# Layer-norm inverse standard deviation moved from ScalarE and a VectorE reciprocal to VectorE arithmetic alone, with fewer activation-table loads

A Trainium2 kernel in raw Bass, reviewed for correctness before it was run.

## The reference

~~~python
import numpy as np
import jax
import jax.numpy as jnp
def _softmax(x, axis=-1):
    return jax.nn.softmax(x, axis=axis)
def _gelu(x):
    return jax.nn.gelu(x, approximate=True)
def _silu(x):
    return jax.nn.silu(x)
def _sigmoid(x):
    return jax.nn.sigmoid(x)
def _layernorm(x, axis=-1, eps=1e-05):
    m = jnp.mean(x, axis=axis, keepdims=True)
    v = jnp.var(x, axis=axis, keepdims=True)
    return (x - m) / jnp.sqrt(v + eps)
def _scatter_add(tgt, idx, src, axis=0):
    return tgt.at[idx].add(src)
def _segment_sum(src, seg, n):
    return jax.ops.segment_sum(src, seg, n)
kernel_name = 'mk_hybrid_d1_jaxref_r4_d95e26'
def setup_inputs(seed: int=0):
    np.random.seed(seed)
    _w = jnp.asarray
    def _L0_attn_a_setup():
        import jax, jax.numpy as jnp
        import numpy as np
        HEAD_NUM = 16
        NEG_BIG = 1000000.0
        key = jax.random.key(seed)
        ks = jax.random.split(key, 5)
        E = 256
        B, S = (1, 1024)
        x = jax.random.normal(ks[0], (B, S, E), dtype=jnp.float32)
        W1 = jax.random.normal(ks[1], (E, 3 * E), dtype=jnp.float32) * (1.0 / np.sqrt(E))
        b1 = jax.random.normal(ks[2], (3 * E,), dtype=jnp.float32) * 0.02
        Wp = jax.random.normal(ks[3], (E, E), dtype=jnp.float32) * (1.0 / np.sqrt(E))
        bp = jax.random.normal(ks[4], (E,), dtype=jnp.float32) * 0.02
        return {'x': x, 'W1': W1, 'b1': b1, 'Wp': Wp, 'bp': bp}
    _L0_attn_a_in = _L0_attn_a_setup()
    def _L0_attn_b_setup():
        import jax, jax.numpy as jnp
        import numpy as np
        B, L, D, H, W = (2, 256, 256, 16, 64)
        DH = D // H
        key = jax.random.key(seed)
        ks = jax.random.split(key, 7)
        scale = 0.02
        return {'x': jax.random.normal(ks[0], (B, L, D), dtype=jnp.float32), 'Wq': jax.random.normal(ks[1], (D, D), dtype=jnp.float32) * scale, 'Wk': jax.random.normal(ks[2], (D, D), dtype=jnp.float32) * scale, 'Wv': jax.random.normal(ks[3], (D, D), dtype=jnp.float32) * scale, 'Wo': jax.random.normal(ks[4], (D, D), dtype=jnp.float32) * scale, 'last_k_init': jax.random.normal(ks[5], (W - 1, H, DH), dtype=jnp.float32), 'last_v_init': jax.random.normal(ks[6], (W - 1, H, DH), dtype=jnp.float32)}
    _L0_attn_b_in = _L0_attn_b_setup()
    def _L0_ffn_setup():
        import jax, jax.numpy as jnp
        import numpy as np
        DIM = 256
        HIDDEN = 768
        SCALE = 1.0 / 127.0
        def _dequant(w_int, dtype):
            return w_int.astype(dtype) * jnp.asarray(SCALE, dtype)
        key = jax.random.key(seed)
        k_x, k_g, k_u, k_d = jax.random.split(key, 4)
        x = jax.random.normal(k_x, (4, 512, DIM), dtype=jnp.float32)
        w_gate = jax.random.randint(k_g, (HIDDEN, DIM), -127, 128, dtype=jnp.int32)
        w_up = jax.random.randint(k_u, (HIDDEN, DIM), -127, 128, dtype=jnp.int32)
        w_down = jax.random.randint(k_d, (DIM, HIDDEN), -127, 128, dtype=jnp.int32)
        return {'x': x, 'w_gate': w_gate, 'w_up': w_up, 'w_down': w_down}
    _L0_ffn_in = _L0_ffn_setup()
    _d = {'L0_attn_a_x': _L0_attn_a_in['x'], 'L0_attn_a_W1': _L0_attn_a_in['W1'], 'L0_attn_a_b1': _L0_attn_a_in['b1'], 'L0_attn_a_Wp': _L0_attn_a_in['Wp'], 'L0_attn_a_bp': _L0_attn_a_in['bp'], 'L0_attn_b_Wq': _L0_attn_b_in['Wq'], 'L0_attn_b_Wk': _L0_attn_b_in['Wk'], 'L0_attn_b_Wv': _L0_attn_b_in['Wv'], 'L0_attn_b_Wo': _L0_attn_b_in['Wo'], 'L0_attn_b_last_k_init': _L0_attn_b_in['last_k_init'], 'L0_attn_b_last_v_init': _L0_attn_b_in['last_v_init'], 'L0_ffn_w_gate': _L0_ffn_in['w_gate'], 'L0_ffn_w_up': _L0_ffn_in['w_up'], 'L0_ffn_w_down': _L0_ffn_in['w_down']}
    _x0 = _d['L0_attn_a_x']
    _d['L0_attn_a_x'] = jax.random.normal(jax.random.fold_in(jax.random.key(seed), 1), (4, 1024, 256), dtype=_x0.dtype)
    del _x0
    return _d
def reference(L0_attn_a_x, L0_attn_a_W1, L0_attn_a_b1, L0_attn_a_Wp, L0_attn_a_bp, L0_attn_b_Wq, L0_attn_b_Wk, L0_attn_b_Wv, L0_attn_b_Wo, L0_attn_b_last_k_init, L0_attn_b_last_v_init, L0_ffn_w_gate, L0_ffn_w_up, L0_ffn_w_down):
    def _L0_attn_a_ref(x, W1, b1, Wp, bp):
        import jax, jax.numpy as jnp
        import numpy as np
        HEAD_NUM = 16
        NEG_BIG = 1000000.0
        B, S, E = x.shape
        H = HEAD_NUM
        d = E // H
        dk = jnp.asarray(d, x.dtype) ** 0.5
        h = x @ W1 + b1
        h = jnp.swapaxes(h.reshape(B, S, H, 3 * d), 1, 2)
        q, k, v = (h[..., :d], h[..., d:2 * d], h[..., 2 * d:])
        w = jnp.einsum('bhqd,bhkd->bhqk', q, k) / dk
        mask = jnp.tril(jnp.ones((S, S), dtype=x.dtype))
        w = jax.nn.softmax(w * mask - (1.0 - mask) * NEG_BIG, axis=-1)
        a = jnp.einsum('bhqk,bhkd->bhqd', w, v)
        a = jnp.swapaxes(a, 1, 2).reshape(B, S, E)
        return a @ Wp + bp
    def _L0_attn_b_ref(x, Wq, Wk, Wv, Wo, last_k_init, last_v_init):
        import jax, jax.numpy as jnp
        import numpy as np
        B, L, D, H, W = (2, 256, 256, 16, 64)
        DH = D // H
        b, l, d = x.shape
        w1, h, dh = last_k_init.shape
        w = w1 + 1
        q = (x @ Wq.T).reshape(b, l, h, dh)
        k = (x @ Wk.T).reshape(b, l, h, dh)
        v = (x @ Wv.T).reshape(b, l, h, dh)
        last_k = jnp.broadcast_to(last_k_init[None], (b, w1, h, dh))
        last_v = jnp.broadcast_to(last_v_init[None], (b, w1, h, dh))
        k_pad = jnp.concatenate([last_k, k], axis=1)
        v_pad = jnp.concatenate([last_v, v], axis=1)
        idx = jnp.arange(l)[:, None] + jnp.arange(w)[None, :]
        k_win = k_pad[:, idx]
        v_win = v_pad[:, idx]
        scores = jnp.einsum('blhd,blwhd->blwh', q, k_win) * dh ** (-0.5)
        attn = jax.nn.softmax(scores, axis=2)
        out = jnp.einsum('blwh,blwhd->blhd', attn, v_win).reshape(b, l, d)
        return out @ Wo.T
    def _L0_ffn_ref(x, w_gate, w_up, w_down):
        import jax, jax.numpy as jnp
        import numpy as np
        DIM = 256
        HIDDEN = 768
        SCALE = 1.0 / 127.0
        def _dequant(w_int, dtype):
            return w_int.astype(dtype) * jnp.asarray(SCALE, dtype)
        wg = _dequant(w_gate, x.dtype)
        wu = _dequant(w_up, x.dtype)
        wd = _dequant(w_down, x.dtype)
        gate = jnp.einsum('bsd,hd->bsh', x, wg)
        up = jnp.einsum('bsd,hd->bsh', x, wu)
        h = jax.nn.silu(gate) * up
        return jnp.einsum('bsh,dh->bsd', h, wd)
    x = L0_attn_a_x
    x = x + _L0_attn_a_ref(_layernorm(x, axis=-1), L0_attn_a_W1, L0_attn_a_b1, L0_attn_a_Wp, L0_attn_a_bp)
    x = x + _L0_ffn_ref(_layernorm(x, axis=-1), L0_ffn_w_gate, L0_ffn_w_up, L0_ffn_w_down)
    x = x + _L0_attn_b_ref(_layernorm(x, axis=-1), L0_attn_b_Wq, L0_attn_b_Wk, L0_attn_b_Wv, L0_attn_b_Wo, L0_attn_b_last_k_init, L0_attn_b_last_v_init)
    x = x + _L0_ffn_ref(_layernorm(x, axis=-1), L0_ffn_w_gate, L0_ffn_w_up, L0_ffn_w_down)
    return x
_drawn_inputs = setup_inputs
def setup_inputs(seed=0):
    import zlib
    import numpy as np
    out = dict(_drawn_inputs(seed))
    spreads = {}
    factors = {'L0_attn_b_Wq': 52.493,
     'L0_attn_b_Wk': 64.0,
     'L0_attn_b_Wv': 64.0,
     'L0_attn_b_Wo': 50.801,
     'L0_attn_b_last_k_init': 64.0,
     'L0_attn_b_last_v_init': 64.0}
    for name, (base, spread) in spreads.items():
        noise = np.random.default_rng([zlib.crc32(name.encode()), seed]).standard_normal(out[name].shape)
        drawn = base * np.exp(spread * noise) if base else spread * noise
        out[name] = jnp.asarray(drawn.astype(out[name].dtype))
    for name, factor in factors.items():
        out[name] = (out[name] * factor).astype(out[name].dtype)
    return out
~~~

## The kernel before

This version passed the check below.

Parts that the change does not touch are left out, as marked.

~~~python
from contextlib import ExitStack
import numpy as np
import concourse.bass as bass
from concourse import mybir
P = 128
B, S, E = 4, 1024, 256
HEADS, DH = 16, 16
GROUPS, HG = 4, 4
W = 64
HIDDEN = 768
NT = S // P
HALF = S // 2
KPAD = W + S + W
SP_ROWS = 6 * DH
MAX_ROWS = SP_ROWS + 2
Q_PART = (0, 1, 0, 1, 2, 0)
K_PART = (0, 0, 1, 1, 0, 2)
M_HID = HIDDEN // P
EPS = 1e-5
QSCALE = 0.25
DEQUANT = float(np.float32(1.0 / 127.0))
MASKED = -1.0e30
RING = 3
V_FIRST = 4
ALU = mybir.AluOpType
ACT = mybir.ActivationFunctionType
AX = mybir.AxisListType
# ... lines 28 to 31 left out
class Plan:
    def __init__(self, causal):
# ... lines 34 to 47 left out
        self.slot = {e: (n + 2) % RING for n, e in enumerate(self.ring)}
        self.before = {e: self.ring[n - RING] if n >= RING else None for n, e in enumerate(self.ring)}
    def units(self, tile, width):
        per = 4 if width <= 256 else 2 if width <= 512 else 1
# ... lines 52 to 60 left out
    def order(self, lead):
# ... lines 62 to 84 left out
        def flush(now, force=lambda e: False):
            nonlocal pe, dve, act
            while later:
                later.sort(key=lambda x: x[0])
                n = next((n for n, (at, e) in enumerate(later) if at <= now or force(e)), None)
                if n is None:
                    return
                at, e = later.pop(n)
# ... lines 93 to 180 left out
PLANS = (Plan(True), Plan(False)) * B
def running(counts):
    return [sum(counts[:n]) for n in range(len(counts) + 1)]
A_BASE = running([GROUPS * p.n_a for p in PLANS])
B_BASE = running([GROUPS * p.n_b for p in PLANS])
V_BASE = running([GROUPS * p.n_j for p in PLANS])
MASKED_BASE = running([GROUPS * p.n_j if p.causal else 0 for p in PLANS])
VT = (NT, NT + 1) * B
VT_BASE = running(VT)
LAYERS = 2 * B
COPIED, NORMED = 2 * GROUPS - 2, 2 * GROUPS
GU_SLOT = (0, 2, 0, 2, 1, 0, 2, 1, 0, 2, 1, 0)
def layers_kernel(nc, x, att_a, att_b, b_qk, b_v, wp_a, wp_b, b_p, w_gu, w_dn, k_init, v_init, out):
    img_qkv = [nc.dram_tensor(f"img_qkv{a}", [P, 3072], F32, kind="Internal").ap() for a in range(2)]
    img_wp = [nc.dram_tensor(f"img_wp{a}", [P, 1024], F32, kind="Internal").ap() for a in range(2)]
    img_gu = nc.dram_tensor("img_gu", [P, 6144], F32, kind="Internal").ap()
    ones_dram = nc.dram_tensor("ones_dram", [2, HEADS * KPAD], BF16, kind="Internal").ap()
    with ExitStack() as ctx:
# ... lines 199 to 209 left out
        def sem(name):
            return ctx.enter_context(nc.semaphore(name))
        ring = ctx.enter_context(nc.psum_tensor("ring", [P, RING, 2, 512], F32))
        opsum = ctx.enter_context(nc.psum_tensor("opsum", [P, 2, 512], F32))
        X = sb("X", [P, NT, E], F32)
# ... lines 215 to 240 left out
        V = sb("V", [P, NT + 1, HEADS, DH, 2], F32)
# ... lines 242 to 257 left out
        bias_qk = sb("bias_qk", [P, 4], F32)
        bias_q4 = sb("bias_q4", [P, 4], F32)
        v_pre = sb("v_pre", [W, E], F32)
        k_pre = sb("k_pre", [P, 2, 3, W], BF16)
        stats = sb("stats", [P, NT, 6], F32)
        mv = sb("mv", [P, NT, 2], F32)
        std = sb("std", [P, NT], F32)
        rstd = sb("rstd", [P, NT], F32)
        sums = sb("sums", [P, 2, 16], F32)
        rsum = sb("rsum", [P, 2, 16], F32)
        table = sb("table", [P, 9], F32)
        second = sb("second", [P, 2], F32)
        wide = sb("wide", [1, 1], I32)
        k_raw = at("k_raw", r_p, [P, 2, W], F32)
        k_res = at("k_res", r_p + 1024, [P, 2, 2, W], F32)
        mask_f = at("mask_f", r_p + 4096, [P, 3, P + W], F32)
        ones_b = at("ones_b", r_p + 8192, [P, 2, 144], BF16)
        bv_col = at("bv_col", r_p + 9216, [P, 2], F32)
        bv_all = at("bv_all", r_p + 9344, [P, 2, P], F32)
        s_small = sem("small_loaded")
        s_raw = [sem(f"raw_loaded{n}") for n in range(6)]
        s_first = sem("weights_first_part")
        s_split = sem("weights_split")
        s_img = [sem("image_stored0"), sem("image_stored1")]
        s_pool = sem("pool_setup")
        s_bias = sem("value_bias_projected")
        s_wide = sem("second_part_of_gate_and_up")
        s_wide_dn = sem("second_part_of_down")
        s_dve = sem("dve_setup")
        s_ones = sem("ones_stored")
        arrived = sem("engines_arrived")
        go_on = {n: sem(f"go_on_{n}") for n in ("pool", "dve", "act", "pe")}
        out_stored = sem("out_stored")
        names = {}
        for n in ("x_in qkv_in wp_in gu_in ones_in kpads stats_done aggr_done std_done rstd_done xn_done "
                  "turned xhi_done xlo_done qk_ready qk_evac part_hi part_rest part_mid part_lo stack0 stack1 stack2 "
                  "v_ready v_done masked direct a_ready a_max t_ready peak_hi peak_done peak_rows "
                  "b_ready exp_done pv_done o_copied sums_out0 sums_out1 rsum_done rsum_back0 rsum_back1 "
                  "bcast_done on_f on_hi_done on_lo_done packed0 packed1 x_bias proj_ready res_done "
                  "gu_ready gate_done hid_done h_hi_done h_lo_done table_in").split():
            names[n] = sem(n)
        (x_in, qkv_in, wp_in, gu_in, ones_in, kpads, stats_done, aggr_done, std_done, rstd_done, xn_done,
         turned, xhi_done, xlo_done, qk_ready, qk_evac, part_hi, part_rest, part_mid, part_lo, stack0, stack1, stack2,
         v_ready, v_done, masked, direct, a_ready, a_max, t_ready, peak_hi, peak_done, peak_rows,
         b_ready, exp_done, pv_done, o_copied, sums_out0, sums_out1, rsum_done, rsum_back0, rsum_back1,
         bcast_done, on_f, on_hi_done, on_lo_done, packed0, packed1, x_bias, proj_ready, res_done,
         gu_ready, gate_done, hid_done, h_hi_done, h_lo_done, table_in) = names.values()
        stack_in = (stack0, stack1, stack2)
        sums_out = (sums_out0, sums_out1)
        rsum_back = (rsum_back0, rsum_back1)
        packed = (packed0, packed1)
        weights = [(w_gu, 2 * 2 * HIDDEN, True), (att_a, 2 * 768, False), (att_b, 2 * 768, False),
                   (w_dn, M_HID * 256, True), (wp_a, 2 * 256, False), (wp_b, 2 * 256, False)]
        block = ctx.enter_context(nc.Block())
        next_x = range(1, LAYERS - 1, 2)
        def set_up(eng, go):
            eng.sem_inc(arrived, 1)
            eng.wait_ge(go, 1)
            eng.sem_clear(go)
        def split_at(n):
            i, width = n % 2, weights[n][1]
            if n == 3:
                return (raw[n][:].rearrange("p (m c) -> p m c", m=M_HID),
                        w_dn_sb[:, :, 0:256], w_dn_sb[:, :, 256:512])
            return raw[n][:], st_hi[i][:, 0:width], st_lo[i][:, 0:width]
        def stored_before(n):
            return 64 * len([m for m in range(n % 2, n, 2) if m != 3])
        def flat(slot):
            return ring[:, slot, :, :].rearrange("p a c -> p (a c)")
        def heads_of(slot, unit, width):
            return flat(slot).rearrange("p (h c) -> p h c", c=unit[3])[:, 0:unit[2], 0:width]
        def part_of(n):
            heads, h, which = n // 4, n // 2 % 2, n % 2
            if which == 0:
                return q_part[:, heads, :, HALF * h:HALF * h + HALF]
            return k_part[:, heads, :, cols(h)]
# ... lines 334 to 337 left out
        def cols(h):
            return slice(W + HALF * h, W + HALF * h + HALF)
        @block.gpsimd
        def _(pool):
            pool.memset(ident[:], 0.0).then_inc(s_pool, 1)
            pool.memset(mask_f[:], MASKED).then_inc(s_pool, 1)
            pool.wait_ge(s_pool, 1)
            pool.affine_select(out=ident[:], in_=ident[:], compare_op=ALU.not_equal, fill=1.0, base=0,
                               pattern=[[-1, P]], channel_multiplier=1).then_inc(s_pool, 1)
            pool.wait_ge(s_pool, 3)
            pool.affine_select(out=mask_f[:, 0, 0:P], in_=mask_f[:, 0, 0:P], compare_op=ALU.is_gt, fill=0.0,
                               base=0, pattern=[[1, P]], channel_multiplier=-1).then_inc(s_pool, 1)
            for n, lo in ((1, 1), (2, 0)):
                m = mask_f[:, n, :]
                pool.affine_select(out=m, in_=m, compare_op=ALU.is_gt, fill=0.0, base=lo,
                                   pattern=[[-1, P + W]], channel_multiplier=1).then_inc(s_pool, 1)
            pool.wait_ge(s_pool, 6)
            for n, lo in ((1, 1), (2, 0)):
                m = mask_f[:, n, :]
                pool.affine_select(out=m, in_=m, compare_op=ALU.is_ge, fill=MASKED, base=lo + W - 1,
                                   pattern=[[-1, P + W]], channel_multiplier=1).then_inc(s_pool, 1)
            pool.memset(ones_b[:], 1.0).then_inc(s_pool, 1)
# ... lines 360 to 366 left out
            for a in range(LAYERS):
# ... lines 368 to 373 left out
                if causal:
                    pool.wait_ge(x_in, 8 * a + 16)
                    pool.wait_ge(out_stored, 16 * a)
                    pool.tensor_tensor(X[:], x_next[:], bias_p[:, None, :].to_broadcast([P, NT, E]),
                                       ALU.add).then_inc(x_bias, 1)
                    pool.wait_ge(x_bias, a + 1)
                    pool.memset(onf[:], 0.0).then_inc(x_bias, 1)
                plan = PLANS[a]
                for e in plan.events:
                    kind, g, k = e
                    if kind == "H":
                        pool.wait_ge(on_hi_done, NORMED * a + plan.nth[e] + 1)
                        o = normed(g)[:, k, :]
                        pool.tensor_tensor(o.bitcast(F32R), o, o_hi[:, k, :].bitcast(F32),
                                           ALU.subtract).then_inc(on_lo_done, 1)
                    elif causal and kind == "B" and k + 1 in plan.b_upto:
                        j = plan.b_units[k][0]
                        pool.wait_ge(exp_done, B_BASE[a] + g * plan.n_b + k + 1)
                        block = probs[:, (g * plan.n_j + j) % 2, :, 0:P]
                        pool.affine_select(out=block, in_=block, compare_op=ALU.is_ge, fill=0.0, base=0,
                                           pattern=[[0, HG], [1, P]],
                                           channel_multiplier=-1).then_inc(masked, 1)
                if causal:
                    pool.wait_ge(pv_done, V_BASE[a + 1])
                    pool.tensor_copy(k_part[:, :, :, 0:W], k_pre[:]).then_inc(kpads, 1)
                    pool.memset(k_part[:, :, :, W + S:], 0.0).then_inc(kpads, 1)
                for k in range(12):
                    n, m = divmod(k, M_HID)
                    pool.wait_ge(h_hi_done, 12 * a + k + 1)
                    c = slice(HALF * n, HALF * n + HALF)
                    pool.tensor_tensor(h_lo[:, m, c], hid[:, k % 2, :], h_hi[:, m, c].bitcast(F32),
                                       ALU.subtract).then_inc(h_lo_done, 1)
        @block.vector
        def _(dve):
            def stats_of(n, t):
                src = x_next if n % 4 == 3 else X
                if n % 4 < 3:
                    dve.wait_ge(res_done, NT * n + t + 1)
                dve.bn_stats(stats[:, t, :], src[:, t, :]).then_inc(stats_done, 1)
                dve.wait_ge(stats_done, NT * (n + 1) + t + 1)
                dve.bn_aggr(mv[:, t, :], stats[:, t, :]).then_inc(aggr_done, 1)
            def scale(n, h):
                src = x_next if n % 4 == 3 else X
                base = n + 1
                dve.wait_ge(std_done, 2 * base + h + 1)
                dve.reciprocal(rstd[:, 4 * h:4 * h + 4], std[:, 4 * h:4 * h + 4]).then_inc(rstd_done, 1)
                dve.wait_ge(rstd_done, 2 * base + h + 1)
                if 2 * base + h:
                    dve.wait_ge(turned, 2 * base + h)
                for t in range(4 * h, 4 * h + 4):
                    dve.tensor_scalar(xn[:, t % 4, :], src[:, t, :], mv[:, t, 0:1], rstd[:, t:t + 1],
                                      ALU.subtract, ALU.mult).then_inc(xn_done, 1)
            def second_part(h, base):
                dve.wait_ge(xhi_done, 2 * base + h + 1)
                dve.tensor_tensor(xt_lo[:, :, cols(h)], ring[:, h, :, :], xt_hi[:, :, cols(h)].bitcast(F32),
                                  ALU.subtract).then_inc(xlo_done, 1)
            def residual(n, t, psum):
                dve.wait_ge(proj_ready, NT * n + t + 1)
                dve.tensor_tensor(X[:, t, :], X[:, t, :], psum[:, 0:E], ALU.add).then_inc(res_done, 1)
            def parts(a, n):
                dve.wait_ge(part_hi, 8 * a + n + 1)
                if n >= 4:
                    dve.wait_ge(part_lo, 8 * a + n - 3)
                part = part_of(n)
                dve.tensor_tensor(rest[:, n % 4, :], t32[:, n % 2, :], part[:, 0, :],
                                  ALU.subtract).then_inc(part_rest, 1)
                dve.wait_ge(part_rest, 8 * a + n + 1)
                dve.tensor_copy(part[:, 1, :], rest[:, n % 4, :]).then_inc(part_mid, 1)
            def attention(a):
                plan = PLANS[a]
                for e in plan.events:
                    kind, g, k = e
                    if kind == "Q":
                        if not plan.causal and (g, k) == (0, 1):
                            second_part(1, 2 * a)
                        for which in range(2):
                            parts(a, 4 * g + 2 * k + which)
                    elif kind == "A":
                        i, h, heads, _ = unit = plan.a_units[k]
                        dve.wait_ge(a_ready, A_BASE[a] + g * plan.n_a + k + 1)
                        dve.tensor_reduce(peak[:, g % 2, :].rearrange("p (h i) -> p h i", i=NT)[:, h:h + heads, i],
                                          heads_of(plan.slot[e], unit, plan.a_width(i)),
                                          AX.X, ALU.max).then_inc(a_max, 1)
                    elif kind == "T":
# ... lines 458 to 461 left out
                        src = ring[0:32, plan.slot[e], 0, 0:P]
                        dve.tensor_scalar(peak_b[:, 0, :], src, -1.0, None, ALU.mult).then_inc(peak_hi, 1)
                        dve.wait_ge(peak_hi, n + 1)
                        dve.scalar_tensor_tensor(out=peak_b[:, 1, :], in0=src, scalar=-1.0,
                                                 in1=peak_b[:, 0, :], op0=ALU.mult,
                                                 op1=ALU.subtract).then_inc(peak_done, 1)
                    elif kind == "R":
                        dve.wait_ge(sums_out[k], 16 * ((GROUPS - 1) * a + g + 1))
                        dve.reciprocal(rsum[:, k, :], sums[:, k, :]).then_inc(rsum_done, 1)
                    elif kind == "M":
                        dve.wait_ge(rsum_back[k], 16 * ((GROUPS - 1) * a + g + 1))
                        dve.stream_shuffle(onf[:, k, :], onf[:, k, :], [0] * 32).then_inc(bcast_done, 1)
                        dve.wait_ge(bcast_done, NORMED * a + plan.nth[e] + 1)
                        dve.tensor_tensor(onf[:, k, :], osb[:, k, :], onf[:, k, :], ALU.mult).then_inc(on_f, 1)
                    elif kind == "D":
                        dve.wait_ge(pv_done, V_BASE[a] + plan.n_j * g + plan.last[k] + 1)
                        dve.wait_ge(on_f, NORMED * a + plan.nth["M", g - 1, k] + 1)
                        dve.stream_shuffle(osb[:, k, :], opsum[:, k, :], [1] * 32).then_inc(bcast_done, 1)
                        dve.wait_ge(bcast_done, NORMED * a + plan.nth[e] + 1)
                        dve.reciprocal(osb[:, k, :], osb[:, k, :]).then_inc(direct, 1)
                        dve.wait_ge(direct, 2 * a + k + 1)
                        dve.tensor_tensor(osb[:, k, :], opsum[:, k, :], osb[:, k, :], ALU.mult).then_inc(on_f, 1)
                    elif kind == "O":
                        if plan.causal and k == 0:
# ... lines 486 to 495 left out
            def ffn(a):
                n = 2 * a + 1
                for k in range(12):
# ... lines 499 to 501 left out
                    dve.scalar_tensor_tensor(out=hid[:, k % 2, :], in0=ring[:, GU_SLOT[k], 1, :],
                                             scalar=DEQUANT * DEQUANT, in1=gate[:, k % 2, :],
                                             op0=ALU.mult, op1=ALU.mult).then_inc(hid_done, 1)
                    if k == 1:
                        second_part(1, 2 * a + 1)
# ... lines 507 to 510 left out
                    if a in next_x and k >= 8:
                        if k == 8:
                            dve.wait_ge(x_in, 8 * a + 24)
                        stats_of(n, 2 * (k - 8))
                        stats_of(n, 2 * (k - 8) + 1)
# ... lines 516 to 538 left out
            def stats_first():
                dve.wait_ge(x_in, 16)
                for t in range(NT):
                    dve.bn_stats(stats[:, t, :], x_next[:, t, :]).then_inc(stats_done, 1)
                    dve.wait_ge(stats_done, t + 1)
                    dve.bn_aggr(mv[:, t, :], stats[:, t, :]).then_inc(aggr_done, 1)
            stats_first()
            for n, (_, _, ints) in enumerate(weights):
# ... lines 547 to 557 left out
                if n == 0:
                    scale(-1, 0)
                    dve.wait_ge(s_small, 16 * 6)
                    dve.tensor_copy(bv_all[:], bv_col[:, :, None].to_broadcast([P, 2, P])).then_inc(s_bias, 1)
                elif n == 1:
                    second_part(0, 0)
# ... lines 564 to 571 left out
            dve.wait_ge(s_wide, 4)
            dve.tensor_scalar(wide[:], second[0:1, 1:2], 0.0, None, ALU.is_gt).then_inc(s_wide, 1)
            dve.wait_ge(s_wide, 5)
            dve.wait_ge(s_pool, 15)
# ... lines 576 to 578 left out
            dve.tensor_copy(mask_b[:], mask_f[:, 2, :]).then_inc(s_split, 1)
            for m in range(4):
                dve.tensor_scalar(bias_q4[:, m:m + 1], bias_qk[:, m:m + 1], (QSCALE, 1.0)[m % 2], None,
                                  ALU.mult).then_inc(s_split, 1)
            done = 2 * len(weights) + 8
            dve.tensor_copy(k_pre[:, :, 0, :], k_raw[:]).then_inc(s_split, 1)
            for n in range(2):
                dve.wait_ge(s_split, done + 1)
                src = k_raw[:] if n == 0 else k_res[:, :, 0, :]
                dve.tensor_tensor(k_res[:, :, n, :], src, k_pre[:, :, n, :], ALU.subtract).then_inc(s_split, 1)
                dve.wait_ge(s_split, done + 2)
                dve.tensor_copy(k_pre[:, :, n + 1, :], k_res[:, :, n, :]).then_inc(s_split, 1)
                done += 2
            dve.wait_ge(s_split, done + 1)
            dve.wait_ge(s_bias, 2)
            dve.tensor_tensor(bias_p[:], bias_p[:], ring[:, 2, 0, 0:E], ALU.add).then_inc(s_bias, 1)
            dve.wait_ge(s_bias, 3)
            for i in range(2):
                dve.wait_ge(s_img[i], 64 * (3, 2)[i])
            dve.wait_ge(s_ones, 32)
            dve.engine_nop().then_inc(s_dve, 1)
            set_up(dve, go_on["dve"])
            for a in range(LAYERS):
                attention(a)
                ffn(a)
        @block.scalar
        def _(act):
            def first_of_weights(n):
                act.wait_ge(s_raw[n], 16)
                act.wait_ge(s_split, 2 * n + 1)
                if n >= 2:
                    act.wait_ge(s_img[n % 2], stored_before(n))
                src, hi, _ = split_at(n)
                act.activation(hi, src, ACT.Copy).then_inc(s_first, 1)
            def root(h, base):
                act.wait_ge(aggr_done, NT * base + 4 * h + 4)
                act.activation(std[:, 4 * h:4 * h + 4], mv[:, 4 * h:4 * h + 4, 1], ACT.Sqrt,
                               bias=EPS).then_inc(std_done, 1)
            def first_of_turned(h, base):
                act.wait_ge(turned, 2 * base + h + 1)
                act.activation(xt_hi[:, :, cols(h)], ring[:, h, :, :], ACT.Copy).then_inc(xhi_done, 1)
            def load_table(function, n):
                act.activation(table[:, n % 8:n % 8 + 1], table[:, 8:9], function).then_inc(table_in, 1)
            def value(a, t):
                act.wait_ge(v_ready, VT_BASE[a] + t + 1)
                rows = slice(W if a % 2 and t == 0 else 0, P)
                if a % 2 and t == 0:
                    act.activation(V[0:W, 0, :, :, 0], v_pre[:].rearrange("p (h d) -> p h d", d=DH),
                                   ACT.Copy).then_inc(v_done, 1)
                act.activation(V[rows, t, :, :, 0],
                               opsum[rows, t % 2, 0:E].rearrange("p (h d) -> p h d", d=DH),
                               ACT.Copy).then_inc(v_done, 1)
            def attention(a):
                plan = PLANS[a]
                for e in plan.events:
                    kind, g, k = e
                    if kind == "P":
                        value(a, k)
                    elif kind == "Q":
                        for which in range(2):
                            n = 8 * a + 4 * g + 2 * k + which
                            m = 2 * g + which
                            act.wait_ge(qk_ready, n + 1)
                            if n >= 2:
                                act.wait_ge(part_rest, n - 1)
                                act.wait_ge(part_hi, n - 1)
                            act.activation(t32[:, n % 2, :], ring[:, plan.slot[e], which, :], ACT.Identity,
                                           bias=bias_q4[:, m:m + 1] if plan.causal else 0.0,
                                           scale=(QSCALE, 1.0)[which]).then_inc(qk_evac, 1)
                            act.wait_ge(qk_evac, n + 1)
                            act.activation(part_of(n - 8 * a)[:, 0, :], t32[:, n % 2, :],
                                           ACT.Copy).then_inc(part_hi, 1)
                        if not plan.causal and (g, k) == (0, 0):
                            first_of_turned(1, 2 * a)
                        if (g, k) == (1, 1):
                            load_table(ACT.Exp, 4 * a)
                    elif kind == "B":
                        jt, h, heads, _ = unit = plan.b_units[k]
                        j = g * plan.n_j + jt
                        if k == 0 and g == 0:
                            for s in stack_in:
                                act.wait_ge(s, 192 * (a + 1))
                        act.wait_ge(b_ready, B_BASE[a] + g * plan.n_b + k + 1)
                        if j >= 2:
                            act.wait_ge(pv_done, V_BASE[a] + j - 1)
                        w = plan.b_width(jt)
                        act.activation(probs[:, j % 2, h:h + heads, 0:w], heads_of(plan.slot[e], unit, w),
                                       ACT.Exp).then_inc(exp_done, 1)
                    elif kind == "C":
                        act.wait_ge(pv_done, V_BASE[a] + plan.n_j * g + plan.last[k] + 1)
                        if g:
                            act.wait_ge(on_f, NORMED * a + plan.nth["M", g - 1, k] + 1)
                        elif plan.causal:
                            act.wait_ge(x_bias, a + 2)
                        else:
                            act.wait_ge(packed[k], 128 * a)
                        act.activation(osb[:, k, :], opsum[:, k, :], ACT.Copy).then_inc(o_copied, 1)
                    elif kind == "H":
                        mult = ("D" if g == GROUPS - 1 else "M", g, k)
                        act.wait_ge(on_f, NORMED * a + plan.nth[mult] + 1)
                        if 4 * a + g:
                            act.wait_ge(packed[k], 32 * (4 * a + g))
                        act.activation(o_hi[:, k, :], normed(g)[:, k, :], ACT.Copy).then_inc(on_hi_done, 1)
                load_table(ACT.Sqrt, 4 * a + 1)
                root(0, 2 * a + 1)
                first_of_turned(0, 2 * a + 1)
                root(1, 2 * a + 1)
                load_table(ACT.Silu, 4 * a + 2)
            def ffn(a):
                n = 2 * a + 1
                def first_part(k):
                    n, m = divmod(k, M_HID)
                    act.wait_ge(hid_done, 12 * a + k + 1)
                    act.activation(h_hi[:, m, HALF * n:HALF * n + HALF], hid[:, k % 2, :],
                                   ACT.Copy).then_inc(h_hi_done, 1)
                for k in range(12):
                    if k == 2:
                        first_of_turned(1, 2 * a + 1)
                    act.wait_ge(gu_ready, 12 * a + k + 1)
                    if k >= 2:
                        act.wait_ge(hid_done, 12 * a + k - 1)
                    act.activation(gate[:, k % 2, :], ring[:, GU_SLOT[k], 0, :], ACT.Silu,
                                   scale=DEQUANT).then_inc(gate_done, 1)
                    if k:
                        first_part(k - 1)
                first_part(11)
                if a % 2 == 0 or a in next_x:
                    load_table(ACT.Sqrt, 4 * a + 3)
                    root(0, n + 1)
                    first_of_turned(0, n + 1)
                    root(1, n + 1)
                if a in next_x:
                    first_of_turned(1, n + 1)
            root(0, 0)
            root(1, 0)
            for n in range(len(weights)):
                first_of_weights(n)
                if n in (0, 1):
                    first_of_turned(n, 0)
            set_up(act, go_on["act"])
            for a in range(LAYERS):
                attention(a)
                ffn(a)
        @block.tensor
        def _(pe):
            def turn(h, base):
                for tt in range(4):
                    pe.wait_ge(xn_done, NT * base + 4 * h + tt + 1)
                    for k in range(2):
                        last = pe.transpose(ring[:, h, k, P * tt:P * tt + P], xn[:, tt, P * k:P * k + P],
                                            ident[:])
                last.then_inc(turned, 1)
            def qk(a, e):
                _, p, n = e
                pe.wait_ge(xlo_done, 4 * a + n + 1)
                for which in range(2):
                    m = 2 * p + which
                    dst = ring[:, PLANS[a].slot[e], which, :]
                    for k in range(2):
                        hi = w_qkv[:, 512 * k + P * m:512 * k + P * m + P]
                        lo = w_qkv[:, 1024 + 512 * k + P * m:1024 + 512 * k + P * m + P]
                        pe.matmul(dst, hi, xt_hi[:, k, cols(n)], start=(k == 0), stop=False)
                        pe.matmul(dst, hi, xt_lo[:, k, cols(n)], start=False, stop=False)
                        last = pe.matmul(dst, lo, xt_hi[:, k, cols(n)], start=False, stop=(k == 1))
                    last.then_inc(qk_ready, 1)
            def value(a, t):
                c = P * t + (0 if a % 2 else W)
                if t == 0:
                    pe.wait_ge(res_done, 2 * NT * a)
# ... lines 748 to 756 left out
            def project(a, t):
                if t % 4 == 0:
                    pe.wait_ge(packed[t // 4], 128 * (a + 1))
                if t == 0:
                    pe.wait_ge(wp_in, 16 * (a + 1))
                if t >= 3:
                    pe.wait_ge(res_done, 2 * NT * a + t - 2)
# ... lines 764 to 770 left out
            def attention(a):
                plan = PLANS[a]
                pe.wait_ge(qkv_in, 16 * (a + 1))
                released = {"A": (a_max, A_BASE[a], plan.n_a), "B": (exp_done, B_BASE[a], plan.n_b),
                            "T": (peak_done, 4 * a, 1)}
                def slot_free(e):
                    if plan.before[e]:
# ... lines 778 to 780 left out
                        else:
                            s, base, per = released[kind]
                            pe.wait_ge(s, base + g * per + k + 1)
                def masks(slot, unit, width, mask):
                    _, _, heads, per = unit
                    w = mask.shape[-1]
                    together = 2 if per == 256 else 1
                    for n in range(0, heads, together):
                        dst = flat(slot)[:, per * n:per * (n + together)]
                        dst = dst.rearrange("p (h c) -> p h c", h=together)[:, :, width - w:width]
                        last = pe.matmul(dst, ident_b[:], mask[:, None, :].to_broadcast([P, together, w]),
                                         start=False, stop=True, skip_group_check=True)
                    return last
                for e in plan.events:
# ... lines 795 to 828 left out
                    elif kind == "B":
                        if k == 0:
                            pe.wait_ge(peak_rows, 32 * (4 * a + g + 1))
                            if g == 0:
                                pe.wait_ge(ones_in, 16 * (a + 1))
                        slot_free(e)
                        j, h0, heads, per = unit = plan.b_units[k]
# ... lines 836 to 878 left out
            def ffn(a, wide_weights):
# ... lines 880 to 901 left out
                def down(t):
# ... lines 903 to 912 left out
                    last.then_inc(proj_ready, 1)
                pe.wait_ge(gu_in, 32 * (a + 1))
                for k in range(12):
                    gate_up(k)
# ... lines 917 to 959 left out
        def _(sp):
            x_rows = x.rearrange("b (t p) e -> b p t e", p=P)
            out_rows = out.rearrange("b (t p) e -> b p t e", p=P)
            def load(n):
                src, _, ints = weights[n]
                sp.dma_start((raw_i if ints else raw)[n][:], src).then_inc(s_raw[n], 16)
            sp.dma_start(x_next[:], x_rows[0]).then_inc(x_in, 16)
            load(0)
            load(1)
# ... lines 969 to 974 left out
            def store(n):
# ... lines 976 to 991 left out
                elif n == 0:
                    for s, t in enumerate((hi, lo)):
                        for k in range(2):
                            c = slice(1536 * k, 1536 * k + 1536)
                            sp.dma_start(img_gu[:, 3072 * s + 1536 * k:3072 * s + 1536 * k + 1536],
                                         t[:, c]).then_inc(s_img[i], 16)
# ... lines 998 to 1001 left out
            def load_qkv(a):
                sp.dma_start(w_qkv[:].bitcast(F32), img_qkv[a]).then_inc(qkv_in, 16)
            for n in range(3):
                store(n)
# ... lines 1006 to 1011 left out
            def load_gu(a, part, groups):
                sp.wait_ge(b_ready, B_BASE[a] + groups * PLANS[a].n_b)
                sp.dma_start(w_gu_sb[:, part, :, :].rearrange("p k c -> p (k c)").bitcast(F32),
                             img_gu[:, 3072 * part:3072 * part + 3072]).then_inc(gu_in, 16)
            def attention(a):
                plan = PLANS[a]
                if a:
                    sp.wait_ge(proj_ready, 2 * NT * a)
                sp.dma_start(k_st[SP_ROWS:MAX_ROWS, :, :].rearrange("p h c -> p (h c)"),
                             ones_dram).then_inc(ones_in, 16)
                if not plan.causal:
                    sp.wait_ge(kpads, a + 1)
                def stack(which, heads, half, part):
                    n = 8 * a + 4 * heads + 2 * (1 if half is None else half) + which
                    sp.wait_ge((part_hi, part_mid, part_lo)[part], n + 1)
                    lo, hi = (0, S) if half is None else (HALF * half, HALF * half + HALF)
                    at_heads = slice(8 * heads, 8 * heads + 8)
                    for blk in range(6):
                        if (Q_PART, K_PART)[which][blk] != part:
                            continue
                        rows = slice(blk, SP_ROWS, 6)
                        if which == 0:
                            dst, src = q_st[rows, at_heads, lo:hi], q_part[:, heads, part, lo:hi]
                        else:
                            c = slice(W + lo - (W if a % 2 and lo == 0 else 0),
                                      W + hi + (W if a % 2 and hi == S else 0))
                            dst, src = k_st[rows, at_heads, c], k_part[:, heads, part, c]
                        sp.dma_start(dst, src).then_inc(stack_in[2 if heads else half], 16)
                for heads, half in ((0, 0), (0, 1), (1, None)):
                    for which, part in ((0, 0), (0, 1), (1, 0), (0, 2), (1, 1), (1, 2)):
                        stack(which, heads, half, part)
                sp.dma_start(wp_sb[:].rearrange("p g c -> p (g c)").bitcast(F32), img_wp[a % 2]).then_inc(wp_in, 16)
                for e in plan.events:
                    kind, g, k = e
# ... lines 1046 to 1058 left out
                    elif kind == "K":
                        sp.wait_ge(on_lo_done, NORMED * a + plan.nth["H", g, k] + 1)
                        rows = slice(64 * (g % 2), 64 * (g % 2) + 64)
                        c = slice(HALF * k, HALF * k + HALF)
                        for dst, src in ((on_hi, o_hi), (on_lo, normed(g))):
                            sp.dma_start(dst[rows, g // 2, c].bitcast(F32),
# ... lines 1065 to 1074 left out
            for a in range(LAYERS):
                b = a // 2
                attention(a)
                if a in next_x:
                    for k in range(2):
                        sp.wait_ge(packed[k], 128 * (a + 1))
                    sp.dma_start(x_next[:], x_rows[b + 1]).then_inc(x_in, 16)
                if a < LAYERS - 1:
                    sp.wait_ge(proj_ready, 2 * NT * a + NT)
# ... lines 1084 to 1090 left out
def kernel(L0_attn_a_x, L0_attn_a_W1, L0_attn_a_b1, L0_attn_a_Wp, L0_attn_a_bp, L0_attn_b_Wq, L0_attn_b_Wk,
# ... lines 1092 to 1129 left out
    for name, a in data.items():
        a = np.ascontiguousarray(a)
        arrays[f"in_{name}"] = a
        args.append(nc.dram_tensor(f"in_{name}", a.shape, mybir.dt.from_np(a.dtype), kind="ExternalInput").ap())
    args.append(nc.dram_tensor("y", (B, S, E), F32, kind="ExternalOutput").ap())
# ... lines 1135 to 1138 left out
~~~

## The change

The change takes the layer norm's square root off ScalarE. `scale` now computes the inverse standard deviation on VectorE with five small instructions on `[P, 4]` slices that end in a Newton step of the form y·(1.5 − 0.5·a·y²). The `std_done` handshake, the `root` activations and both Sqrt table loads per layer go away, so ScalarE switches only between Exp and Silu. The short round trip between the two engines before each normalisation disappears as well.

~~~diff
--- before.py
+++ after.py
@@ -288,16 +288,16 @@
         arrived = sem("engines_arrived")
         go_on = {n: sem(f"go_on_{n}") for n in ("pool", "dve", "act", "pe")}
         out_stored = sem("out_stored")
         names = {}
-        for n in ("x_in qkv_in wp_in gu_in ones_in kpads stats_done aggr_done std_done rstd_done xn_done "
+        for n in ("x_in qkv_in wp_in gu_in ones_in kpads stats_done aggr_done rstd_done xn_done "
                   "turned xhi_done xlo_done qk_ready qk_evac part_hi part_rest part_mid part_lo stack0 stack1 stack2 "
                   "v_ready v_done masked direct a_ready a_max t_ready peak_hi peak_done peak_rows "
                   "b_ready exp_done pv_done o_copied sums_out0 sums_out1 rsum_done rsum_back0 rsum_back1 "
                   "bcast_done on_f on_hi_done on_lo_done packed0 packed1 x_bias proj_ready res_done "
                   "gu_ready gate_done hid_done h_hi_done h_lo_done table_in").split():
             names[n] = sem(n)
-        (x_in, qkv_in, wp_in, gu_in, ones_in, kpads, stats_done, aggr_done, std_done, rstd_done, xn_done,
+        (x_in, qkv_in, wp_in, gu_in, ones_in, kpads, stats_done, aggr_done, rstd_done, xn_done,
          turned, xhi_done, xlo_done, qk_ready, qk_evac, part_hi, part_rest, part_mid, part_lo, stack0, stack1, stack2,
          v_ready, v_done, masked, direct, a_ready, a_max, t_ready, peak_hi, peak_done, peak_rows,
          b_ready, exp_done, pv_done, o_copied, sums_out0, sums_out1, rsum_done, rsum_back0, rsum_back1,
          bcast_done, on_f, on_hi_done, on_lo_done, packed0, packed1, x_bias, proj_ready, res_done,
@@ -414,11 +414,23 @@
                 dve.bn_aggr(mv[:, t, :], stats[:, t, :]).then_inc(aggr_done, 1)
             def scale(n, h):
                 src = x_next if n % 4 == 3 else X
                 base = n + 1
-                dve.wait_ge(std_done, 2 * base + h + 1)
-                dve.reciprocal(rstd[:, 4 * h:4 * h + 4], std[:, 4 * h:4 * h + 4]).then_inc(rstd_done, 1)
-                dve.wait_ge(rstd_done, 2 * base + h + 1)
+                c = slice(4 * h, 4 * h + 4)
+                at = 5 * (2 * base + h)
+                dve.wait_ge(aggr_done, NT * base + 4 * h + 4)
+                dve.tensor_scalar(rstd[:, c], mv[:, c, 1], EPS, None, ALU.add).then_inc(rstd_done, 1)
+                dve.wait_ge(rstd_done, at + 1)
+                dve.scalar_tensor_tensor(out=std[:, c], in0=mv[:, c, 1], scalar=EPS, in1=rstd[:, c],
+                                         op0=ALU.add, op1=ALU.mult).then_inc(rstd_done, 1)
+                dve.wait_ge(rstd_done, at + 2)
+                dve.scalar_tensor_tensor(out=std[:, c], in0=std[:, c], scalar=-0.5, in1=rstd[:, c],
+                                         op0=ALU.mult, op1=ALU.mult).then_inc(rstd_done, 1)
+                dve.wait_ge(rstd_done, at + 3)
+                dve.tensor_scalar(std[:, c], std[:, c], 1.5, None, ALU.add).then_inc(rstd_done, 1)
+                dve.wait_ge(rstd_done, at + 4)
+                dve.tensor_tensor(rstd[:, c], rstd[:, c], std[:, c], ALU.mult).then_inc(rstd_done, 1)
+                dve.wait_ge(rstd_done, at + 5)
                 if 2 * base + h:
                     dve.wait_ge(turned, 2 * base + h)
                 for t in range(4 * h, 4 * h + 4):
                     dve.tensor_scalar(xn[:, t % 4, :], src[:, t, :], mv[:, t, 0:1], rstd[:, t:t + 1],
@@ -609,12 +621,8 @@
                 if n >= 2:
                     act.wait_ge(s_img[n % 2], stored_before(n))
                 src, hi, _ = split_at(n)
                 act.activation(hi, src, ACT.Copy).then_inc(s_first, 1)
-            def root(h, base):
-                act.wait_ge(aggr_done, NT * base + 4 * h + 4)
-                act.activation(std[:, 4 * h:4 * h + 4], mv[:, 4 * h:4 * h + 4, 1], ACT.Sqrt,
-                               bias=EPS).then_inc(std_done, 1)
             def first_of_turned(h, base):
                 act.wait_ge(turned, 2 * base + h + 1)
                 act.activation(xt_hi[:, :, cols(h)], ring[:, h, :, :], ACT.Copy).then_inc(xhi_done, 1)
             def load_table(function, n):
@@ -650,9 +658,9 @@
                                            ACT.Copy).then_inc(part_hi, 1)
                         if not plan.causal and (g, k) == (0, 0):
                             first_of_turned(1, 2 * a)
                         if (g, k) == (1, 1):
-                            load_table(ACT.Exp, 4 * a)
+                            load_table(ACT.Exp, 2 * a)
                     elif kind == "B":
                         jt, h, heads, _ = unit = plan.b_units[k]
                         j = g * plan.n_j + jt
                         if k == 0 and g == 0:
@@ -678,13 +686,10 @@
                         act.wait_ge(on_f, NORMED * a + plan.nth[mult] + 1)
                         if 4 * a + g:
                             act.wait_ge(packed[k], 32 * (4 * a + g))
                         act.activation(o_hi[:, k, :], normed(g)[:, k, :], ACT.Copy).then_inc(on_hi_done, 1)
-                load_table(ACT.Sqrt, 4 * a + 1)
-                root(0, 2 * a + 1)
+                load_table(ACT.Silu, 2 * a + 1)
                 first_of_turned(0, 2 * a + 1)
-                root(1, 2 * a + 1)
-                load_table(ACT.Silu, 4 * a + 2)
             def ffn(a):
                 n = 2 * a + 1
                 def first_part(k):
                     n, m = divmod(k, M_HID)
@@ -702,16 +707,11 @@
                     if k:
                         first_part(k - 1)
                 first_part(11)
                 if a % 2 == 0 or a in next_x:
-                    load_table(ACT.Sqrt, 4 * a + 3)
-                    root(0, n + 1)
                     first_of_turned(0, n + 1)
-                    root(1, n + 1)
                 if a in next_x:
                     first_of_turned(1, n + 1)
-            root(0, 0)
-            root(1, 0)
             for n in range(len(weights)):
                 first_of_weights(n)
                 if n in (0, 1):
                     first_of_turned(n, 0)
~~~

## The check

The check is the build for the chip, then a run in the instruction-level simulator with its race detector on. The run must end, and the outputs must be finite and agree with the reference within bounds. The ways it can end:

A. it passes
B. a data race: two accesses to the same memory (SBUF, PSUM or DRAM) that nothing orders, a PSUM bank conflict among them
C. a semaphore race: a wait that different increments can meet, or an increment or clear that is not ordered with a wait and can change what the wait sees
D. deadlock or hang: instructions wait on each other for ever, whether the build finds the cycle, the simulator stops, or the run times out
E. NaN or inf turns up in an output or on the way
F. wrong values: finite, but they differ from the reference by more than the check allows
G. a read of memory that was never written or still holds another tile's data, or an access out of bounds
H. the build refuses the kernel: no space, an operand or instruction that the hardware rules do not allow, or a check of the builder such as low-precision accumulation
I. the chip stops the program with an error

## The review, before the run

**Numerics of the new chain.** Write a = var + EPS and follow `scale` instruction by instruction.
- `tensor_scalar(rstd, mv, EPS, None, ALU.add)` leaves rstd = a.
- The first `scalar_tensor_tensor` gives std = (var + EPS)·rstd = a².
- The second gives std = −0.5·a²·a = −0.5·a³.
- Adding 1.5 and multiplying by `rstd` gives a·(1.5 − 0.5·a³).

This is one Newton step for 1/√a, but its seed is y = a. No line forms a seed near a^(−0.5): the second scalar is `None`, and there is no power, root or reciprocal. For a = 1 + δ the seed is off by about 1.5δ, and one step leaves about −3.4δ². The result is good only very near a = 1.

**Values along the layers.**
- First norm: x is standard normal over 256 columns, so δ is about 0.09. The error is typically 2 to 3 %, and much more in the tail rows.
- Second norm: row 0 attends only to itself, so its variance is near 2. The formula gives 2·(1.5 − 4) = −5 where 0.707 is wanted.
- Third norm: the integer weights over 127 have variance about 1/3.
  - Gate and up then have a deviation near 9.2, and the hidden values near 60.
  - The FFN output has a deviation near √(768/3)·60 ≈ 960, so a ≈ 9e5.
  - The result is about −0.5·a⁴ ≈ −3e23, and `xn` reaches about 3e26.
  - Row 0, already inflated by its wrong second norm, can overflow in `xn` itself.
- Layer `a = 1` projects those values. With Wq and Wk entries near 1, q and k are around 1e27 or more.
  - Their products, near 1e54, exceed fp32 in PSUM.
  - The scores become ±inf or NaN, and the peak subtraction and Exp carry this into `probs`, `opsum` and X.

VectorE computes in fp32 (the Trainium skill, "VectorE: DVE Perf Modes"), so the intermediates gain no extra range.

**Semaphore counts.** `rstd_done` now rises by five per call, and `at = 5 * (2 * base + h)` matches it. Calls run in order of 2·base + h, as the old wait `2 * base + h + 1` already required. With 16 norms the count ends at 160. `std_done` is gone from both the name string and the tuple, in the same position.

**Same-engine hazards.** Each of the five steps is waited for by its successor (`at + 1` to `at + 5`). That is needed, since the same page says a VectorE read after write is not safe by program order alone. The first step waits for `aggr_done` at `NT * base + 4 * h + 4`, which also covers `mv[:, t, 0:1]`. In-place updates of `std` and `rstd` use identical patterns.

**Ordering that ScalarE used to supply.** `root` followed `first_part(11)`, so `xn_done` formerly implied that ScalarE's ring reads had ended.
- After the FFN, `scale` still follows `hid` 11 on VectorE, or the old version would have deadlocked. The `gate` value read by that instruction implies ScalarE's read of ring slot 0 has ended.
- After attention, the projection depends on `packed`, and through the value matmuls on `exp_done`.
- `turn` therefore still writes ring slots 0 and 1 after their readers. `xn` keeps its `turned` wait.

**Deadlock.** ScalarE loses waits and gains none. VectorE waits on its own earlier `bn_aggr`, which the old chain needed first too.

**Tables.** `load_table` indices become 2a and 2a + 1, and `n % 8` stays within the eight output columns. Exp is loaded before the B units and Silu before the gates. The remaining functions are Copy and Identity.

**Shapes and rules.** `mv[:, c, 1]`, `std[:, c]` and `rstd[:, c]` are all `[P, 4]` fp32 in SBUF. `std` is written before it is read. The local `at` and `c` shadow nothing used inside `scale`.

**Least trust:** the seed written by the first `tensor_scalar` in `scale`. The first two norms alone would give finite wrong values, but the third norm drives the run out of fp32 range.

Chances: A 2 %, B 2 %, C 1 %, D 1 %, E 87 %, F 5 %, G 1 %, H 1 %, I 0 %.

Forecast: E

## The result

The version produced NaN or inf.

~~~text
NonfiniteError: ring has 76 nonfinite elements, 0.0579833984375%
~~~

## The repair

A later version passed the same check. Against the failing version:

~~~diff
--- before.py
+++ after.py
@@ -11,18 +11,19 @@
 NT = S // P
 HALF = S // 2
 KPAD = W + S + W
 SP_ROWS = 6 * DH
 MAX_ROWS = SP_ROWS + 2
 Q_PART = (0, 1, 0, 1, 2, 0)
 K_PART = (0, 0, 1, 1, 0, 2)
 M_HID = HIDDEN // P
 EPS = 1e-5
+ROOT_GUESS = float(0x5F3759DF)
 QSCALE = 0.25
 DEQUANT = float(np.float32(1.0 / 127.0))
 MASKED = -1.0e30
 RING = 3
 V_FIRST = 4
 ALU = mybir.AluOpType
 ACT = mybir.ActivationFunctionType
 AX = mybir.AxisListType
 F32 = mybir.dt.float32
@@ -257,18 +258,19 @@
         bias_p = sb("bias_p", [P, E], F32)
         bias_qk = sb("bias_qk", [P, 4], F32)
         bias_q4 = sb("bias_q4", [P, 4], F32)
         v_pre = sb("v_pre", [W, E], F32)
         k_pre = sb("k_pre", [P, 2, 3, W], BF16)
         stats = sb("stats", [P, NT, 6], F32)
         mv = sb("mv", [P, NT, 2], F32)
         std = sb("std", [P, NT], F32)
         rstd = sb("rstd", [P, NT], F32)
+        half_var = sb("half_var", [P, NT], F32)
         sums = sb("sums", [P, 2, 16], F32)
         rsum = sb("rsum", [P, 2, 16], F32)
         table = sb("table", [P, 9], F32)
         second = sb("second", [P, 2], F32)
         wide = sb("wide", [1, 1], I32)
         k_raw = at("k_raw", r_p, [P, 2, W], F32)
         k_res = at("k_res", r_p + 1024, [P, 2, 2, W], F32)
         mask_f = at("mask_f", r_p + 4096, [P, 3, P + W], F32)
         ones_b = at("ones_b", r_p + 8192, [P, 2, 144], BF16)
@@ -410,32 +412,38 @@
                 if n % 4 < 3:
                     dve.wait_ge(res_done, NT * n + t + 1)
                 dve.bn_stats(stats[:, t, :], src[:, t, :]).then_inc(stats_done, 1)
                 dve.wait_ge(stats_done, NT * (n + 1) + t + 1)
                 dve.bn_aggr(mv[:, t, :], stats[:, t, :]).then_inc(aggr_done, 1)
             def scale(n, h):
                 src = x_next if n % 4 == 3 else X
                 base = n + 1
                 c = slice(4 * h, 4 * h + 4)
-                at = 5 * (2 * base + h)
+                y, t, v = rstd[:, c], std[:, c], mv[:, c, 1]
+                at = 13 * (2 * base + h)
                 dve.wait_ge(aggr_done, NT * base + 4 * h + 4)
-                dve.tensor_scalar(rstd[:, c], mv[:, c, 1], EPS, None, ALU.add).then_inc(rstd_done, 1)
-                dve.wait_ge(rstd_done, at + 1)
-                dve.scalar_tensor_tensor(out=std[:, c], in0=mv[:, c, 1], scalar=EPS, in1=rstd[:, c],
-                                         op0=ALU.add, op1=ALU.mult).then_inc(rstd_done, 1)
+                dve.tensor_scalar(t, v, EPS, None, ALU.add).then_inc(rstd_done, 1)
+                dve.tensor_scalar(half_var[:, c], v, EPS, -0.5, ALU.add, ALU.mult).then_inc(rstd_done, 1)
                 dve.wait_ge(rstd_done, at + 2)
-                dve.scalar_tensor_tensor(out=std[:, c], in0=std[:, c], scalar=-0.5, in1=rstd[:, c],
-                                         op0=ALU.mult, op1=ALU.mult).then_inc(rstd_done, 1)
+                dve.tensor_scalar(y.bitcast(I32), t.bitcast(I32), 1, None,
+                                  ALU.arith_shift_right).then_inc(rstd_done, 1)
                 dve.wait_ge(rstd_done, at + 3)
-                dve.tensor_scalar(std[:, c], std[:, c], 1.5, None, ALU.add).then_inc(rstd_done, 1)
-                dve.wait_ge(rstd_done, at + 4)
-                dve.tensor_tensor(rstd[:, c], rstd[:, c], std[:, c], ALU.mult).then_inc(rstd_done, 1)
-                dve.wait_ge(rstd_done, at + 5)
+                dve.tensor_scalar(y.bitcast(I32), y.bitcast(I32), -1.0, ROOT_GUESS, ALU.mult,
+                                  ALU.add).then_inc(rstd_done, 1)
+                for n in range(3):
+                    dve.wait_ge(rstd_done, at + 4 + 3 * n)
+                    dve.tensor_tensor(t, y, y, ALU.mult).then_inc(rstd_done, 1)
+                    dve.wait_ge(rstd_done, at + 5 + 3 * n)
+                    dve.tensor_tensor(t, t, half_var[:, c], ALU.mult).then_inc(rstd_done, 1)
+                    dve.wait_ge(rstd_done, at + 6 + 3 * n)
+                    dve.scalar_tensor_tensor(out=y, in0=t, scalar=1.5, in1=y, op0=ALU.add,
+                                             op1=ALU.mult).then_inc(rstd_done, 1)
+                dve.wait_ge(rstd_done, at + 13)
                 if 2 * base + h:
                     dve.wait_ge(turned, 2 * base + h)
                 for t in range(4 * h, 4 * h + 4):
                     dve.tensor_scalar(xn[:, t % 4, :], src[:, t, :], mv[:, t, 0:1], rstd[:, t:t + 1],
                                       ALU.subtract, ALU.mult).then_inc(xn_done, 1)
             def second_part(h, base):
                 dve.wait_ge(xhi_done, 2 * base + h + 1)
                 dve.tensor_tensor(xt_lo[:, :, cols(h)], ring[:, h, :, :], xt_hi[:, :, cols(h)].bitcast(F32),
                                   ALU.subtract).then_inc(xlo_done, 1)
~~~

## Which parts matter

Each of these was run through the same check:

- only the part of the repair at lines 20 to 20 (from `QSCALE = 0.25`) of the failing version: produced NaN or inf, as before
- only the part of the repair at lines 266 to 266 (from `sums = sb("sums", [P, 2, 16], F32)`) of the failing version: produced NaN or inf, as before
- the repair without its part at lines 419 to 432 (from `at = 5 * (2 * base + h)`) of the failing version: produced NaN or inf, as before

## Why

**The fault.** The new `scale` applies a Newton step for 1/√a to a seed that is not an estimate of 1/√a. With a = var + EPS:

- `dve.tensor_scalar(rstd[:, c], mv[:, c, 1], EPS, None, ALU.add)` leaves the seed y = a.
- The first `scalar_tensor_tensor` gives a·y = a².
- The second gives −0.5·a²·y = −0.5·a³.
- Adding 1.5 and multiplying by `rstd` gives a·(1.5 − 0.5·a³).

From a positive seed, one such step is accurate only if the seed is close to a^(−0.5). Here the seed is close only when a is near 1, and for large a the result grows like −0.5·a⁴. After multiplication by a deviation of √a, `xn` grows like half the ninth power of the deviation.

**How the message can arise.** 76 elements at 0.0579833984375 % means a view of 131072 elements, which is 128 × 2 × 512: one whole ring slot. `first_of_turned` and `second_part` read exactly such a view, `ring[:, h, :, :]`. Reads of one half slot, such as the gate and the query/key evacuation, have 65536 elements and do not fit. Score reads through `heads_of` can also span a whole slot, so the size alone does not single out these two.

The third norm, which feeds layer `a = 1`, supplies the values. Token 0 attends only to itself in layer 0, so its variance at the second norm is near 2. At a = 1.87, taken as an example, the wrong factor is about −3.3, and normalised values have a deviation of about 4.5 instead of 1. The FFN scales roughly with the square, so its output deviation rises from about 960 to about 20000.

Half the ninth power of 20000 is about 3e38, the edge of fp32. Some of that token's 256 features then overflow in `xn` and reach the ring through `turn`. A count of 76 is plausible for one such row. This placement is an inference; the message names neither the instruction, the layer nor the token.

**The repair.** The replaced body of `scale` is what cures it.

- It forms a real seed: the bits of a are shifted right by one and subtracted from `ROOT_GUESS`, through `I32` views.
- It then runs `for n in range(3):`, each trip computing y·(1.5 − 0.5·a·y²) with `half_var` holding −0.5·a.

A seed a few per cent off is brought to fp32 accuracy by three quadratic steps, whatever the size of a.

The integer subtraction runs in fp32, which the Trainium skill ("VectorE: DVE Perf Modes") gives as exact only below 2^24. The rounding touches only low bits of the seed, and the Newton steps absorb it. The new count agrees: 2 + 1 + 1 + 3·3 = 13 increments, as in `at = 13 * (2 * base + h)`.

The runs of parts agree. The constant alone and the allocation of `half_var` alone each still produced NaN or inf: nothing used them. The repair without the body of `scale` failed in the same way. The other two parts only supply names that the new body uses.

**Not settled.** No run shows whether a correct seed with fewer than three steps would pass. No run shows whether values that stayed finite would have failed the comparison; the arithmetic says they would.

## On a chip

Yes: the wrong formula is in the instructions themselves, so a chip would compute the same wrong normalisation, with errors of some per cent at the first norm and overflow after the FFN. This rests on the code's arithmetic; nothing shown says that a chip would report it, and it was not run there.

## The review in hindsight

The forecast and the cause were right. The deciding step was writing out each instruction as an expression in a, "leaves rstd = a", and then noting that "No line forms a seed near a^(−0.5)". Carrying variances through the layers, instead of stopping at a ≈ 1, separated E from F.

One likely flaw lies in the place. The review leaned on query–key products near 1e54 in PSUM and treated overflow in `xn` as something row 0 "can" do. Products of that size would make far more than 76 of 131072 elements nonfinite, and the size of the view matches the `ring[:, h, :, :]` reads of the turned `xn`. The aside about row 0 therefore fits the message better than the main route, though the message does not prove it.

## What to carry to other kernels

When a library function is replaced by an iteration, write each instruction as an algebraic expression and check the seed separately from the step: a correct Newton step with a poor seed can diverge. Evaluate the result at the largest and smallest inputs that later layers produce, not only at the first layer, where data of unit variance keeps the error small. Matching semaphore counts and correct waits do not show that the formula is right. When a tool gives a count and a percentage, divide them to get the size of the view, and look for the reads of that size, of which there may be several.
